# A change to a kernel

A Trainium2 kernel in raw Bass. Each change is traced through the code before it is run; then its result is given, and at the end why.

## The inputs

The reference program's inputs, by name, type and shape:

~~~text
x: float32 [4, 256, 256]
ctx_512: float32 [4, 256, 64]
L0_attn_Wq: float32 [256, 256]
L0_attn_bq: float32 [256]
L0_attn_Wk: float32 [256, 256]
L0_attn_bk: float32 [256]
L0_attn_Wv: float32 [256, 256]
L0_attn_bv: float32 [256]
L0_attn_Wo: float32 [256, 256]
L0_attn_bo: float32 [256]
L0_xattn_Wq: float32 [64, 64]
L0_xattn_Wk: float32 [64, 64]
L0_xattn_gamma_raw: float32 []
L0_ffn_router_w: float32 [8, 256]
L0_ffn_gate_up_proj: float32 [8, 256, 1024]
L0_ffn_down_proj: float32 [8, 512, 256]
L0_ffn_shared_gate_w: float32 [256, 512]
L0_ffn_shared_up_w: float32 [256, 512]
L0_ffn_shared_down_w: float32 [512, 256]
L1_attn_slope_rate: float32 [16, 1, 1]
L1_attn_w_qkv: float32 [6144, 256]
L1_attn_w_gate: float32 [2048, 256]
L1_attn_w_out: float32 [256, 2048]
L1_attn_norm_w: float32 [2048]
L1_xattn_W: float32 [1, 128]
L1_xattn_b: float32 [1]
L1_ffn_Wg: float32 [2, 256]
L1_ffn_W0a: float32 [512, 256]
L1_ffn_b0a: float32 [512]
L1_ffn_W0b: float32 [256, 512]
L1_ffn_b0b: float32 [256]
L1_ffn_W1a: float32 [512, 256]
L1_ffn_b1a: float32 [512]
L1_ffn_W1b: float32 [256, 512]
L1_ffn_b1b: float32 [256]
~~~

## The kernel

This version passes the check below. Parts that the changes do not touch are left out, as marked.

~~~python
from contextlib import ExitStack
import concourse.bass as bass
from concourse import mybir
from concourse.alu_op_type import AluOpType as ALU
ACT = mybir.ActivationFunctionType
F32 = mybir.dt.float32
F32R = mybir.dt.float32r
U32 = mybir.dt.uint32
I32 = mybir.dt.int32
X = mybir.AxisListType.X
P = 128
B, S, E = 4, 256, 256
T = B * S // P
TB = S // P
K = E // P
H0, D0 = 16, 16
HB = P // D0
C = 64
TOPK = int(S * 0.3)
NEXP, FI = 8, 512
FB = FI // P
NSLOT = T + NEXP - 1
# ... lines 23 to 28 stand in the diff
class Chain:
    def __init__(self, eng, sem, base=0):
        self.eng, self.sem, self.base, self.n = eng, sem, base, 0
    def __call__(self, ins):
        ins.then_inc(self.sem, 1)
        self.n += 1
        self.eng.wait_ge(self.sem, self.base + self.n)
def wait_past(eng, sem, value):
    if not isinstance(value, int) or value > 0:
        eng.wait_ge(sem, value)
def decoder(nc, a, sorted_in, sorted_out, out, STOP=9):
    ctx = ExitStack()
    with ctx:
        base = -(-nc.sbuf_base // 64) * 64
        cursor = [base]
        def sb(name, shape, dt=F32):
            n = 4
            for s in shape[1:]:
                n *= s
            at = cursor[0]
            cursor[0] = at + -(-n // 64) * 64
            assert cursor[0] <= nc.sbuf_usable_end, (name, cursor[0] - nc.sbuf_usable_end)
            return nc.alloc_sbuf_tensor_at(name, shape, dt, offset=at)
# ... lines 52 to 56 left out
        at_xn = cursor[0]
        xn = sb("xn", [P, T, E])
        at_xh = cursor[0]
        xh = sb("xh", [P, K, B * S], F32R)
        at_xl = cursor[0]
        xl = sb("xl", [P, K, B * S], F32R)
        ident = sb("ident", [P, P])
        before = sb("before", [P, P])
        ones = sb("ones", [P, P])
        headmask = sb("headmask", [P, HB])
# ... lines 67 to 74 left out
        top8 = sb("top8", [P, T, 8])
        nmax = sb("nmax", [P, PR, 2])
        psums = sb("psums", [P, 2, TB, H0])
        prec = sb("prec", [P, TB, H0])
        small_end = cursor[0] + 4096
        cursor[0] = small_end
        at_g = cursor[0]
        gu = sb("gu", [P, NEXP, K, 2 * FI])
        at_gu_tail = cursor[0] - 3 * K * 2 * FI * 4
        at_r = cursor[0]
        at_s = cursor[0]
        sgh, sgl, suh, sul = (sb(n, [P, K, FI], F32R) for n in ("sgh", "sgl", "suh", "sul"))
        at_c = cursor[0]
        qT = sb("qT", [P, K, B * S])
        kT = sb("kT", [P, K, B * S])
        v = sb("v", [P, T, E])
        awh = sb("awh", [P, 4, K, E], F32R)
        awl = sb("awl", [P, 4, K, E], F32R)
        alibi = sb("alibi", [P, H0, S])
        at_raw = cursor[0]
        aw = sb("aw", [P, 4, K, E])
        cursor[0] = at_raw
        on = sb("on", [P, TB, E])
# ... lines 98 to 104 stand in the diff
        tanh_sim = sb("tanh_sim", [P, TB, S])
        mask = sb("mask", [P, TB, S])
        span = mask[:, 0, :]
        adj_sum = sb("adj_sum", [P, TB, S])
# ... lines 109 to 118 stand in the diff
        head_raw = sb("head_raw", [P, 2, K, 3 * D1])
        v_raw = sb("v_raw", [P, K, 2 * D1])
        dn = sb("dn", [P, NEXP, FB, E])
        sd = sb("sd", [P, FB, E])
        hT = sb("hT", [P, FB, HALF])
        gate = sb("gate", [P, 2, HALF])
        xg = sb("xg", [P, 3, E])
        xgT = sb("xgT", [P, 2, K, P])
        rgate = sb("rgate", [P, 2, FI])
        rh = sb("rh", [P, 2, FI])
        rhT = sb("rhT", [P, 2, FB, P])
# ... lines 130 to 138 stand in the diff
        score = sb("score", [P, T])
        which = sb("which", [P, T])
        onehot = sb("onehot", [P, NEXP, T])
        upto = sb("upto", [P, NEXP, T])
        place = sb("place", [P, NEXP, T])
        ntiles = sb("ntiles", [P, NEXP])
        ends = sb("ends", [P, NEXP])
        starts = sb("starts", [P, NEXP])
        slotf = sb("slotf", [P, T])
        slot = sb("slot", [P, T], U32)
        cmp = sb("cmp", [P, NEXP, T])
        cmp2 = sb("cmp2", [1, NSLOT + 1, NEXP])
        tilef = sb("tilef", [1, NSLOT + 1])
        tile_expert = sb("tile_expert", [1, NSLOT + 1], I32)
        end_c = cursor[0]
        cursor[0] = at_yg
        lgT = sb("lgT", [NEXP, B * S])
        cursor[0] = at_s
# ... lines 157 to 160 left out
        cursor[0] = at_g
        heads = sb("heads", [P, H1, B * S])
        cursor[0] = at_c + K * 8 * D1 * 4
        decay = sb("decay", [P, H1, S + P])
        masked = sb("masked", [P, 2, TB, S + P])
        at_q = cursor[0]
# ... lines 167 to 172 left out
        cursor[0] = at_xn
        squares = sb("squares", [P, 2, HALF])
        square_sum = sb("square_sum", [P, 2, HALF])
        cursor[0] = at_q
# ... lines 177 to 184 left out
        assert cursor[0] <= at_q + 8 * B * S * 4
        cursor[0] = at_c + K * 8 * D1 * 4
        fb = sb("fb", [P, 2, FB, E])
        pair = sb("pair", [P, T, S])
        ctx2 = sb("ctx2", [C, B * S])
        ex = sb("ex", [C, 2])
        wj = sb("wj", [C, P])
        eb = sb("eb", [P, 1])
        si = sb("si", [P, T])
        assert cursor[0] <= at_q
        cursor[0] = at_g
        f0 = sb("f0", [P, 2, FB, S])
        f1 = sb("f1", [P, 2, FB, S])
        y0 = sb("y0", [P, TB, E])
        y1 = sb("y1", [P, TB, E])
        choice = sb("choice", [P, TB, 2])
        lg2 = sb("lg2", [P, TB, 2])
        cursor[0] = small_end - 2048
        rev = sb("rev", [P, NEXP])
# ... lines 204 to 209 stand in the diff
        rms = sb("rms", [P, T])
        rhalf = sb("rhalf", [P, T])
        x_in = [sem(f"x_in{b}") for b in range(B)]
        aw_in = [sem(f"aw_in{w}") for w in range(4)]
        ctx_in, small_in, shared_in = sem("ctx_in"), sem("small_in"), sem("shared_in")
        gu_in = sem("gu_in")
        consts, const_step = sem("consts"), sem("const_step")
        gam_step = sem("gam_step")
        span_ready, awh_ready, shared_hi = sem("span_ready"), sem("awh_ready"), sem("shared_hi")
        alibi_ready, aw_split, shared_split, bo_added = sem("alibi_ready"), sem("aw_split"), sem("shared_split"), sem("bo_added")
        ln_step = sem("ln_step")
        var_ready, rstd_ready, xn_ready = sem("var_ready"), sem("rstd_ready"), sem("xn_ready")
        xT_ready, xh_ready, xl_ready = sem("xT_ready"), sem("xh_ready"), sem("xl_ready")
        ctx_qk, ctx_qk_out, sim_ready, sim_out = sem("ctx_qk"), sem("ctx_qk_out"), sem("sim_ready"), sem("sim_out")
        q_ready, k_ready, v_ready = sem("q_ready"), sem("k_ready"), sem("v_ready")
        q_out, k_out, v_out = sem("q_out"), sem("k_out"), sem("v_out")
        qm_ready, s_ready, max_ready, p_ready = sem("qm_ready"), sem("s_ready"), sem("max_ready"), sem("p_ready")
        pT_ready, pT_out, pv_ready = sem("pT_ready"), sem("pT_out"), sem("pv_ready")
        o_out, oT_ready, oh_ready, ol_ready, wo_ready = (sem(n) for n in ("o_out", "oT_ready", "oh_ready", "ol_ready", "wo_ready"))
        epi_step, topk_step, tanh_ready, adj_ready, adjT_ready, adj_summed, mask_step = (
            sem(n) for n in ("epi_step", "topk_step", "tanh_ready", "adj_ready", "adjT_ready", "adj_summed", "mask_step"))
        ln3_step = sem("ln3_step")
        rw_in, sd_in, dn_in, zeroed = sem("rw_in"), sem("sd_in"), sem("dn_in"), sem("zeroed")
        lgT_out = sem("lgT_out")
        rw_split, logits_ready, route_step, top_ready, score_ready = (sem(n) for n in ("rw_split", "logits_ready", "route_step", "top_ready", "score_ready"))
# ... lines 235 to 246 left out
        v_in = sem("v_in")
        w_split, distance_ready, slopes_negated, powers_ready, decay_ready = (
            sem(n) for n in ("w_split", "distance_ready", "slopes_negated", "powers_ready", "decay_ready"))
        qd_ready, kd_ready, vd_ready, gd_ready = sem("qd_ready"), sem("kd_ready"), sem("vd_ready"), sem("gd_ready")
        qd_out, kd_out, vd_out, gd_out = sem("qd_out"), sem("kd_out"), sem("vd_out"), sem("gd_out")
        scores_ready, masked_ready, head_ready, head_out, squared, square_added = (
            sem(n) for n in ("scores_ready", "masked_ready", "head_ready", "head_out", "squared", "square_added"))
        wo_scaled, ms_ready, rms_step, rms_ready, y1_ready, y1_added = (
            sem(n) for n in ("wo_scaled", "ms_ready", "rms_step", "rms_ready", "y1_ready", "y1_added"))
        ex_ready, pair_ready, si_out, pair_out, fa_split, fg_split = (
            sem(n) for n in ("ex_ready", "pair_ready", "si_out", "pair_out", "fa_split", "fg_split"))
        fa_in = [sem(f"fa_in{i}") for i in range(2)]
        fg_in, facol_in = sem("fg_in"), sem("facol_in")
        ln45_step = sem("ln45_step")
        up_ready, f0_out, f1_out, f_ready, f_step, choice_step, x_final = (
# ... lines 262 to 269 stand in the diff
        SHARED_AT = (69, 73, 75, 77)
        SLOPES = [2.0 ** (-0.5 * (i + 1)) for i in range(H0)]
        def batch_at(n, offset):
            b, rest = divmod(n - offset, H0)
            return b - 1 if rest == 0 and 1 <= b <= B else None
        block = ctx.enter_context(nc.Block())
        def flat(ap):
            return ap.rearrange("p a b -> p (a b)")
        @block.sync
        def _(sp):
            xv = a["x"].rearrange("b (t p) e -> b p t e", p=P)
            sp.dma_start(ctxT[:], a["ctxT"]).then_inc(ctx_in, 16)
            sp.dma_start(xw[:], a["xw"]).then_inc(ctx_in, 16)
            for b in range(B):
                sp.dma_start(x[:, TB * b:TB * b + TB, :], xv[b]).then_inc(x_in[b], 16)
            for w in range(4):
                sp.dma_start(aw[:, w, :, :], a["aw"][w].rearrange("(k p) n -> p k n", p=P)).then_inc(aw_in[w], 16)
# ... lines 287 to 296 stand in the diff
            sp.dma_start(shared_raw[:, 1], a["su"].rearrange("(k p) n -> p k n", p=P)).then_inc(shared_in, 16)
            sp.wait_ge(consts, 1)
            for j in range(NSLOT):
# ... lines 300 to 307 stand in the diff
            def load_tile(j):
                wait_past(sp, xg_turned, j - 2)
                sp.dma_start(xg[:, j % 3, :], sorted_in[j * P:(j + 1) * P, :]).then_inc(xg_in[j % 3], 16)
            sp.wait_ge(scattered, 16 * T)
            for j in range(3):
                load_tile(j)
            for j in range(NSLOT):
                if j + 3 < NSLOT:
                    load_tile(j + 3)
                sp.wait_ge(y_out, j + 1)
                sp.dma_start(sorted_out[j * P:(j + 1) * P, :], yb[:, j % 2, :]).then_inc(y_stored[j % 2], 16)
            if STOP <= 3:
                sp.wait_ge(done, 1)
                sp.dma_start(out.rearrange("b (t p) e -> p (b t) e", p=P), x[:]).then_inc(out_done, 16)
                sp.wait_ge(out_done, 16)
                return
            sp.dma_start(slopes[:], a["slopes"].broadcast_to([P, H1])).then_inc(slopes_in, 16)
            sp.dma_start(nw[:], a["nw"]).then_inc(nw_in, 16)
            def load_head(h, i):
                if not isinstance(h, int) or h >= 2:
                    sp.wait_ge(w_split, h - 1)
                sp.dma_start(head_raw[:, i], a["heads"][ds(h, 1)].rearrange("o p k n -> p (o k) n")).then_inc(head_in[i], 16)
            def load_v(h):
# ... lines 331 to 333 left out
                sp.dma_start(v_raw[:], a["vpairs"][ds(pair_no, 1)].rearrange("o p k n -> p (o k) n")).then_inc(v_in, 16)
# ... lines 335 to 346 left out
            sp.dma_start(eb[:], a["eb"].broadcast_to([P, 1])).then_inc(late_in, 16)
# ... lines 348 to 356 left out
            sp.dma_start(fbrow[:], a["fbrow"].rearrange("(o r) n -> o r n", o=1).broadcast_to([P, 2, E])).then_inc(facol_in, 16)
# ... lines 358 to 368 left out
        def _(pool):
            step = Chain(pool, const_step)
            step(pool.memset(ones[:], 1.0))
            pool.memset(mhalf[:], -0.5)
            pool.memset(zero_row[:], 0.0)
            pool.affine_select(ident[:], ones[:], [[-1, P]], ALU.is_equal, 0.0, base=0, channel_multiplier=1)
            step(pool.memset(headmask[:], -1.0 / D0 ** 0.5))
            step(pool.affine_select(headmask[:], headmask[:], [[-D0, HB]], ALU.is_ge, 0.0, base=0, channel_multiplier=1))
            pool.affine_select(headmask[:], headmask[:], [[D0, HB]], ALU.is_ge, 0.0, base=D0 - 1, channel_multiplier=-1)
            pool.iota(rev[:], [[-1, NEXP]], base=NEXP, channel_multiplier=0, allow_small_or_imprecise_dtypes=True)
            pool.iota(steps128[:], [[P, T]], base=0, channel_multiplier=0, allow_small_or_imprecise_dtypes=True)
            pool.iota(tile_no[:], [[1, NSLOT + 1]], base=0, channel_multiplier=0, allow_small_or_imprecise_dtypes=True)
            step(pool.memset(notfirst[:], 1.0))
            pool.memset(notfirst[:, :, 0:1], 0.0)
            pool.affine_select(before[:], ones[:], [[1, P]], ALU.is_gt, 0.0, base=0, channel_multiplier=-1)\
                .then_inc(consts, 1)
            step(pool.iota(span[:], [[-1, S]], base=P, channel_multiplier=1, allow_small_or_imprecise_dtypes=True))
            pool.affine_select(span[:], span[:], [[-1, S]], ALU.is_ge, BIG, base=P, channel_multiplier=1)\
                .then_inc(span_ready, 1)
            def root(n, slot):
                pool.wait_ge(var_ready, n + 1)
                pool.tensor_tensor(rstd[:, slot], ve[:, slot], mhalf[:], ALU.pow).then_inc(rstd_ready, 1)
            root(0, 0)
            root(1, 1)
            root(2, 0)
            root(3, 1)
# ... lines 395 to 400 stand in the diff
                if part == 0:
                    pool.tensor_tensor(hi[:, k], shared_raw[:, w, k], ones[:, 0:1].broadcast_to([P, FI]), ALU.mult)\
                        .then_inc(shared_hi, 1)
                else:
                    pool.wait_ge(shared_hi, w * K + K)
                    pool.tensor_tensor(lo[:, k], shared_raw[:, w, k], hi[:, k].bitcast(F32), ALU.subtract)\
                        .then_inc(shared_split, 1)
            def roots_of(b, n):
                pool.wait_ge(var_ready, b * 2 + B + 1 + n)
                pool.tensor_tensor(rstd[:, 0], ve[:, 0], mhalf[:], ALU.pow).then_inc(rstd_ready, 1)
            for n in range(STEPS + TAIL):
                b, h = divmod(n, H0)
# ... lines 413 to 427 stand in the diff
                        split_shared(h // 2)
# ... lines 429 to 437 stand in the diff
                pool.wait_ge(xs_ready, t + 1)
                pool.indirect_dma_start(out=sorted_in, out_offset=bass.IndirectOffsetOnAxis(ap=slot[:, t:t + 1], axis=0),
                                        in_=xn[:, t, :], in_offset=None).then_inc(scattered, 16)
            for i in range(2):
                pool.wait_ge(y_stored[i], 16 * ((NSLOT + 1 - i) // 2))
            for t in range(T):
                pool.indirect_dma_start(out=yg[:, t, :], out_offset=None, in_=sorted_out,
                                        in_offset=bass.IndirectOffsetOnAxis(ap=slot[:, t:t + 1], axis=0))\
                    .then_inc(yg_in[t // TB], 16)
            if STOP <= 3:
                return
            pool.wait_ge(y_ready, NSLOT)
            pool.iota(distance[:, 0:S], [[1, S]], base=0, channel_multiplier=-1, allow_small_or_imprecise_dtypes=True)
            step(pool.iota(distance[:, S:S + P], [[1, P]], base=0, channel_multiplier=-1, allow_small_or_imprecise_dtypes=True))
            pool.tensor_scalar(distance[:], distance[:], 0.0, None, ALU.max).then_inc(distance_ready, 1)
            for b in range(B):
                root(3 * B + b, b % 2)
            def split_head(h, i):
# ... lines 456 to 462 left out
                pool.tensor_tensor(wh[:, i].rearrange("p k n -> p (k n)"), head_raw[:, i].rearrange("p k n -> p (k n)"),
                                   ones[:, 0:1].broadcast_to([P, K * 3 * D1]), ALU.mult).then_inc(whi_ready, 1)
                pool.wait_ge(whi_ready, h + 1)
                pool.tensor_tensor(wl[:, i], head_raw[:, i], wh[:, i].bitcast(F32), ALU.subtract).then_inc(w_split, 1)
            def split_v(h):
# ... lines 468 to 470 left out
                pool.tensor_tensor(vh[:].rearrange("p k n -> p (k n)"), v_raw[:].rearrange("p k n -> p (k n)"),
                                   ones[:, 0:1].broadcast_to([P, K * 2 * D1]), ALU.mult).then_inc(vhi_ready, 2)
                pool.wait_ge(vhi_ready, h + 2)
                pool.tensor_tensor(vl[:], v_raw[:], vh[:].bitcast(F32), ALU.subtract).then_inc(v_split, 2)
            def add_squares(h):
                for half in range(2):
                    pool.wait_ge(squared, 2 * h + half + 1)
                    pool.tensor_tensor(square_sum[:, half], square_sum[:, half], squares[:, half], ALU.add)\
# ... lines 479 to 483 left out
            pool.affine_select(decay[:, :, 0:S], decay[:, :, 0:S], [[0, H1], [1, S]], ALU.is_ge, 0.0, base=0, channel_multiplier=-1)
            pool.affine_select(decay[:, :, S:S + P], decay[:, :, S:S + P], [[0, H1], [1, P]], ALU.is_ge, 0.0, base=0,
                               channel_multiplier=-1).then_inc(decay_ready, 1)
            pool.wait_ge(xl_ready, 3 * B)
            step(pool.memset(square_sum[:], 0.0))
            pool.wait_ge(wo_in, 16)
            pool.wait_ge(nw_in, 16)
            step(pool.tensor_scalar(nw[:], nw[:], 0.5, None, ALU.mult))
            pool.tensor_tensor(wo[:], wo[:], nw[:].unsqueeze(2).broadcast_to([P, H1, E]), ALU.mult).then_inc(wo_scaled, 1)
# ... lines 493 to 509 left out
            for i in range(2):
                pool.wait_ge(fa_in[i], 16)
                step(pool.tensor_copy(fah[:, i], fa[:, i]))
                pool.tensor_tensor(fal[:, i], fa[:, i], fah[:, i].bitcast(F32), ALU.subtract).then_inc(fa_split, 1)
            if STOP == 4:
                return
            for b in range(B):
                root(4 * B + 2 * b, b % 2)
                root(4 * B + 2 * b + 1, b % 2)
                if b == 0 and STOP > 5:
                    pool.wait_ge(fg_in, 16)
                    step(pool.tensor_copy(fgh[:], fg[:]))
                    pool.tensor_tensor(fgl[:], fg[:], fgh[:].bitcast(F32), ALU.subtract).then_inc(fg_split, 1)
        @block.vector
        def _(dve):
            ln = Chain(dve, ln_step)
            def norm_stats(link, src, slot, n_sem=var_ready):
                for t in range(TB):
                    last = dve.bn_stats(stats[:, slot, t, :], src[t])
                link(last)
                for t in range(TB):
                    last = dve.bn_aggr(mv[:, slot, t, :], stats[:, slot, t, :])
                link(last)
                dve.tensor_scalar(ve[:, slot, :], mv[:, slot, :, 1], EPS, None, ALU.add).then_inc(var_ready, 1)
            def normalise(dst, src, slot):
                for t in range(TB):
                    last = dve.tensor_scalar(dst[t], src[t], mv[:, slot, t, 0:1], rstd[:, slot, t:t + 1],
                                             ALU.subtract, ALU.mult)
                return last
            def tiles(buf, b):
                return [buf[:, TB * b + t, :] for t in range(TB)]
            def low_part(n, b):
# ... lines 542 to 563 stand in the diff
                    norm_stats(ln, tiles(x, b), b % 2)
                if b >= 1:
                    dve.wait_ge(rstd_ready, b)
                    normalise(tiles(xn, b - 1), tiles(x, b - 1), (b - 1) % 2).then_inc(xn_ready, TB)
            dve.wait_ge(small_in, 48)
            low_part(0, 0)
# ... lines 570 to 576 stand in the diff
            gs = Chain(dve, gam_step, 1)
            dve.wait_ge(gam_step, 1)
            gs(dve.tensor_scalar(gam[:, 1:2], gam[:, 1:2], 1.0, None, ALU.add))
            gs(dve.reciprocal(gam[:, 2:3], gam[:, 1:2]))
            dve.tensor_scalar(gam[:, 1:2], gam[:, 2:3], -1.0, 1.0, ALU.mult, ALU.add)
            gs(dve.tensor_scalar(gam[:, 3:4], gam[:, 2:3], 0.25, None, ALU.mult))
            def sparse_adjacency(b):
                at = (TOPK - 1) % 8
                dve.wait_ge(topk_step, (b + 1) * TOPK_LINKS)
                for t in range(TB):
                    last = dve.tensor_scalar(mask[:, t, :], sim[:, ds(b * TB + t, 1), :], top8[:, b * TB + t, at:at + 1], None,
                                             ALU.is_ge)
                last.then_inc(mask_step, 1)
                dve.wait_ge(mask_step, b + 1)
                dve.wait_ge(tanh_ready, b + 1)
                dve.scalar_tensor_tensor(flat(adj[:]), flat(tanh_sim[:]), 1.0, flat(mask[:]), ALU.add, ALU.mult)\
                    .then_inc(adj_ready, 1)
            def epilogue(b, part, link):
                xb = x[:, ds(b * TB, TB), :]
                if part == 0:
                    dve.wait_ge(p_ready, b * H0 + H0)
                    link(dve.reciprocal(prec[:], psums[:, b % 2]))
                    dve.wait_ge(pv_ready, b * H0 + H0)
                    dve.tensor_tensor(on[:].rearrange("p t (h d) -> p (t h) d", h=H0),
                                      ps[4 + b % 2][:].rearrange("p (a d) -> p a d", d=D0),
                                      flat(prec[:]).unsqueeze(2).broadcast_to([P, TB * H0, D0]),
                                      ALU.mult).then_inc(o_out, 1)
                elif part == 1:
                    dve.wait_ge(oh_ready, b + 1)
                    dve.tensor_tensor(flat(ol[:]), ps[7][:], flat(oh[:]).bitcast(F32), ALU.subtract).then_inc(ol_ready, 1)
                elif part == "adjacency":
# ... lines 608 to 614 stand in the diff
                    norm_stats(link, [x[:, ds(b * TB + t, 1), :] for t in range(TB)], 0)
                elif part == 3:
                    dve.wait_ge(rstd_ready, b * 2 + B + 1)
                    link(normalise([on[:, t, :] for t in range(TB)], [x[:, ds(b * TB + t, 1), :] for t in range(TB)], 0))
                    link(dve.scalar_tensor_tensor(xb, on[:], gam[:, 1:2], xb, ALU.mult, ALU.add))
                    link(dve.scalar_tensor_tensor(xb, adj_sum[:], gam[:, 3:4], xb, ALU.mult, ALU.add))
                    norm_stats(link, [x[:, ds(b * TB + t, 1), :] for t in range(TB)], 0)
                else:
                    dve.wait_ge(rstd_ready, b * 2 + B + 2)
                    normalise([xn[:, ds(b * TB + t, 1), :] for t in range(TB)],
                              [x[:, ds(b * TB + t, 1), :] for t in range(TB)], 0).then_inc(xn_ready, TB)
            def shared_hidden(i):
                dve.wait_ge(sgate_ready, i + 1)
                wait_past(dve, sdown_ready, (i // FB) * 2)
                dve.tensor_tensor(hT[:, i % FB, :], ps[2 + 2 * (i % 2)][:], gate[:, i % 2, :], ALU.mult)\
                    .then_inc(sh_ready, 1)
            def shared_added(b):
                dve.wait_ge(sdown_ready, b + 1)
                dve.tensor_tensor(x[:, TB * b:TB * b + TB, :], ps[5 + b % 2][:].rearrange("p (t e) -> p t e", t=TB),
                                  x[:, TB * b:TB * b + TB, :], ALU.add).then_inc(sdown_added, 1)
            link = Chain(dve, epi_step)
            for n in range(STEPS + TAIL):
                b, h = divmod(n, H0)
                for offset, part in ((6, 0), (9, 1), (11, "adjacency"), (13, 2), (15, 3), (17, 4)):
                    if batch_at(n, offset) is not None:
                        epilogue(batch_at(n, offset), part, link)
                if batch_at(n, 21) is not None:
                    low_part(B + batch_at(n, 21), batch_at(n, 21))
                if n in SHARED_AT:
                    shared_hidden(SHARED_AT.index(n))
                if n >= STEPS:
                    continue
                dve.wait_ge(s_ready, n + 1)
                wait_past(dve, pT_ready, n - PR + 1)
                if b == 0:
                    dve.wait_ge(alibi_ready, h + 1)
                bank = ps[SCORE_BANKS[n % 3]]
                dve.tensor_tensor_reduce(pr[:, n % PR, 0:P], bank[:, 0:P], alibi[:, h, P:2 * P], 1.0, 3.0e38,
                                         ALU.add, ALU.min, nmax[:, n % PR, 0:1])
                dve.tensor_tensor_reduce(pr[:, n % PR, P:3 * P], bank[:, P:3 * P], alibi[:, h, :], 1.0, 3.0e38,
# ... lines 655 to 661 stand in the diff
            dve.tensor_copy(lgT[:, HALF:2 * HALF], ps[7][0:NEXP, :]).then_inc(lgT_out, 1)
            link = Chain(dve, route_step)
            dve.wait_ge(logits_ready, 2)
            link(dve.tensor_copy(lg[:], ps[0][:, 0:T * NEXP].rearrange("p (t e) -> p t e", t=T)))
            dve.tensor_reduce(toplg[:], lg[:], X, ALU.max).then_inc(top_ready, 1)
            dve.wait_ge(top_ready, 1)
            link(dve.tensor_tensor(hit[:], lg[:], toplg[:].unsqueeze(2).broadcast_to([P, T, NEXP]), ALU.is_equal))
            link(dve.tensor_tensor(hit[:], hit[:], rev[:].unsqueeze(1).broadcast_to([P, T, NEXP]), ALU.mult))
            link(dve.tensor_reduce(which[:], hit[:], X, ALU.max))
            dve.tensor_tensor(onehot[:].rearrange("p e t -> p t e"), rev[:].unsqueeze(1).broadcast_to([P, T, NEXP]),
                              which[:].unsqueeze(2).broadcast_to([P, T, NEXP]), ALU.is_equal).then_inc(onehot_ready, 1)
            dve.wait_ge(counts_ready, 1)
            total = ps[0][:, 128:128 + T * NEXP]
            link(dve.tensor_tensor_scan(flat(upto[:]), flat(notfirst[:]), total, 0.0, ALU.mult, ALU.add))
            link(dve.tensor_tensor(flat(place[:]), flat(upto[:]), total, ALU.subtract))
            link(dve.tensor_tensor(flat(place[:]), ps[0][:, 64:64 + T * NEXP], flat(place[:]), ALU.add))
            link(dve.tensor_tensor(cmp[:], upto[:, :, T - 1:T].broadcast_to([P, NEXP, T]),
                                   steps128[:].unsqueeze(1).broadcast_to([P, NEXP, T]), ALU.is_gt))
            link(dve.tensor_reduce(ntiles[:], cmp[:], X, ALU.add))
            link(dve.tensor_tensor_scan(ends[:], ones[:, 0:NEXP], ntiles[:], 0.0, ALU.mult, ALU.add))
            link(dve.tensor_tensor(starts[:], ends[:], ntiles[:], ALU.subtract))
            link(dve.scalar_tensor_tensor(place[:], starts[:].unsqueeze(2).broadcast_to([P, NEXP, T]), float(P), place[:],
                                          ALU.mult, ALU.add))
            link(dve.tensor_tensor(place[:], place[:], onehot[:], ALU.mult))
            link(dve.tensor_reduce(slotf[:], place[:].rearrange("p e t -> p t e"), X, ALU.add))
            dve.tensor_copy(slot[:], slotf[:]).then_inc(slot_ready, 1)
            link(dve.tensor_tensor(cmp2[:], ends[0:1, :].unsqueeze(1).broadcast_to([1, NSLOT + 1, NEXP]),
                                   tile_no[:].unsqueeze(2).broadcast_to([1, NSLOT + 1, NEXP]), ALU.is_le))
            link(dve.tensor_reduce(tilef[:], cmp2[:], X, ALU.add))
# ... lines 691 to 722 left out
            def add_routed(b):
                dve.wait_ge(yg_in[b], 16 * TB)
                dve.wait_ge(sdown_added, b + 1)
                dve.tensor_tensor(x[:, TB * b:TB * b + TB, :], x[:, TB * b:TB * b + TB, :],
                                  yg[:, TB * b:TB * b + TB, :], ALU.add).then_inc(yg_added, 1)
# ... lines 728 to 736 left out
            def mask_scores(h, i):
                for p in range(2):
                    dve.wait_ge(scores_ready, 2 * h + p + 1)
                    wait_past(dve, head_ready, 2 * h + p - 1)
                    dve.tensor_tensor(masked[:, p], banks[:, 4:6, 0:S + P],
                                      decay[:, ds(h, 1), :].broadcast_to([P, TB, S + P]), ALU.mult).then_inc(masked_ready, 1)
            def gate_head(h, i):
                dve.wait_ge(gd_out, h + 1)
                for p in range(2):
                    dve.wait_ge(head_ready, 2 * h + p + 1)
                    dve.scalar_tensor_tensor(heads[:, ds(h, 1), p * HALF:(p + 1) * HALF], gd[:, i, p * HALF:(p + 1) * HALF],
                                             1.0, ps[6 + p][:], ALU.add, ALU.mult).then_inc(head_out, 1)
# ... lines 749 to 760 left out
            dve.tensor_scalar(ms[:], ps[2][:, 0:T], 1.0 / (H1 * D1), 1e-6, ALU.mult, ALU.add).then_inc(rms_step, 1)
# ... lines 762 to 764 left out
            dve.tensor_scalar(si[:], ps[3][:, 0:T], eb[:, 0:1], None, ALU.add).then_inc(si_out, 1)
            dve.wait_ge(rms_ready, 1)
            l45 = Chain(dve, ln45_step)
            def add_linear(b):
                dve.wait_ge(y1_ready, b + 1)
                for t in range(TB):
                    last = dve.scalar_tensor_tensor(x[:, TB * b + t, :], ps[b % 2][:, t * E:(t + 1) * E],
                                                    rms[:, TB * b + t:TB * b + t + 1], x[:, TB * b + t, :], ALU.mult, ALU.add)
# ... lines 773 to 779 left out
            def add_pair(b):
# ... lines 781 to 783 left out
                l45(dve.scalar_tensor_tensor(xb, xn[:, TB * b:TB * b + TB, :], 1.0 - 0.6, xb, ALU.mult, ALU.add))
                dve.wait_ge(pair_out, TB * b + TB)
                l45(dve.scalar_tensor_tensor(xb, pair[:, TB * b:TB * b + TB, :], 0.6, xb, ALU.mult, ALU.add))
# ... lines 787 to 795 left out
            def relu_hidden(b):
                dve.wait_ge(up_ready, 2 * b + 2)
                wait_past(dve, f_ready, 2 * b - 2)
                for m in range(FB):
                    last = dve.tensor_scalar(f1[:, b % 2, m, :], ps[4 + m // 2][:, (m % 2) * S:(m % 2 + 1) * S],
                                             facol[:, FB + m:FB + m + 1], 0.0, ALU.add, ALU.max)
                last.then_inc(f1_out, 1)
            def combine(b):
                link = Chain(dve, f_step, 3 * b)
                dve.wait_ge(f_ready, 2 * b + 2)
                brow2 = fbrow[:, 0:1, :].broadcast_to([P, TB, E]), fbrow[:, 1:2, :].broadcast_to([P, TB, E])
                link(dve.tensor_tensor(y0[:], ps[2][:].rearrange("p (t e) -> p t e", t=TB), brow2[0], ALU.add))
                link(dve.tensor_tensor(y1[:], ps[3][:].rearrange("p (t e) -> p t e", t=TB), brow2[1], ALU.add))
                for t in range(TB):
                    last = dve.scalar_tensor_tensor(x[:, TB * b + t, :], y0[:, t, :], choice[:, t, 0:1],
                                                    x[:, TB * b + t, :], ALU.mult, ALU.add)
                link(last)
                for t in range(TB):
                    last = dve.scalar_tensor_tensor(x[:, TB * b + t, :], y1[:, t, :], choice[:, t, 1:2],
                                                    x[:, TB * b + t, :], ALU.mult, ALU.add)
                last.then_inc(x_final, 1)
            def choose(b):
# ... lines 818 to 822 left out
                ch(dve.tensor_scalar(choice[:, :, 1:2], choice[:, :, 0:1], -1.0, 1.0, ALU.mult, ALU.add))
# ... lines 824 to 841 left out
        def _(act):
# ... lines 843 to 846 left out
            def distances(first, last):
                for h in range(first, last):
# ... lines 849 to 862 left out
            def project_out(b):
                for bank, s_in, dst, s_out, col in ((0, q_ready, qT, q_out, 0), (1, k_ready, kT, k_out, K)):
                    act.wait_ge(s_in, b + 1)
                    for k in range(K):
                        last = act.activation(dst[:, k, b * S:(b + 1) * S], ps[bank][:, k * S:(k + 1) * S], ACT.Identity,
# ... lines 868 to 870 left out
            for i in range(B):
                act.wait_ge(sim_ready, i + 1)
                act.activation(sim[:, TB * i:TB * i + TB, :], ps[3 + i][:].rearrange("p (t s) -> p t s", t=TB), ACT.Copy,
# ... lines 874 to 879 left out
            distances(8, H0)
# ... lines 881 to 887 left out
            for n in range(STEPS + TAIL):
                b, h = divmod(n, H0)
# ... lines 890 to 906 left out
                if n < STEPS and h == 8:
                    wait_past(act, adj_ready, b)
                    act.activation(tanh_sim[:], sim[:, ds(b * TB, TB), :], ACT.Tanh, scale=0.5).then_inc(tanh_ready, 1)
# ... lines 910 to 1014 left out
        def _(pe):
            def product3(dst, lh, ll, rh, rl, first, last):
                pe.matmul(dst, lh, rh, start=first, stop=False)
# ... lines 1018 to 1032 left out
            def project(b):
                pe.wait_ge(xl_ready, b + 1)
                cols = slice(b * S, (b + 1) * S)
                for w, bank, s_ready_, s_free in ((0, 0, q_ready, q_out), (1, 1, k_ready, k_out)):
                    pe.wait_ge(aw_split, w + 1)
                    wait_past(pe, s_free, b)
                    for m in range(K):
                        mc = slice(m * P, (m + 1) * P)
                        for k in range(K):
                            last = product3(ps[bank][:, m * S:(m + 1) * S], awh[:, w, k, mc], awl[:, w, k, mc],
# ... lines 1043 to 1054 left out
            for t in range(T):
                mm = pe.matmul(ps[3 + t // TB][:, (t % TB) * S:(t % TB + 1) * S], cQ[:, t * P:(t + 1) * P],
                               cK[:, (t // TB) * S:(t // TB + 1) * S], start=True, stop=True)
                if t % TB == TB - 1:
                    mm.then_inc(sim_ready, 1)
# ... lines 1060 to 1074 left out
                for i in range(TB):
                    for j in range(TB):
                        last = pe.transpose(ps[7][:, (i * TB + j) * P:(i * TB + j + 1) * P],
                                            adj[:, j, i * P:(i + 1) * P], ident[:])
                last.then_inc(adjT_ready, 1)
            def heads_out(b):
                pe.wait_ge(adj_summed, b + 1)
                for t in range(TB):
                    for k in range(K):
                        tc = slice(t * P, (t + 1) * P)
                        last = product3(ps[7][:, t * E:(t + 1) * E], oh[:, k, tc], ol[:, k, tc],
                                        awh[:, 3, k, :], awl[:, 3, k, :], k == 0, k == K - 1)
                last.then_inc(wo_ready, 1)
            def scores(n):
                b, h = divmod(n, H0)
# ... lines 1090 to 1097 stand in the diff
                wait_past(pe, pT_out, n - 1)
                for i in range(3):
                    last = pe.transpose(ps[2 + n % 2][:, i * P:(i + 1) * P], pr[:, n % PR, i * P:(i + 1) * P], ident[:])
                last.then_inc(pT_ready, 1)
            def values(n):
                b, h = divmod(n, H0)
                pe.wait_ge(pT_out, n + 1)
                if h == 0:
                    wait_past(pe, o_out, b - 1)
                c0, bank = h * D0, ps[4 + b % 2]
                pe.matmul(bank[:, c0:c0 + D0], prT[:, n % 2, 0:P], v[:, ds(b * TB, 1), c0:c0 + D0],
                          start=True, stop=True)
                pe.matmul(bank[:, E + c0:E + c0 + D0], prT[:, n % 2, P:2 * P], v[:, ds(b * TB, 1), c0:c0 + D0],
                          start=True, stop=False)
                pe.matmul(bank[:, E + c0:E + c0 + D0], prT[:, n % 2, 2 * P:3 * P], v[:, ds(b * TB + 1, 1), c0:c0 + D0],
# ... lines 1113 to 1117 left out
            def shared_up(i):
                half, m = divmod(i, FB)
                cols, mc = slice(half * HALF, (half + 1) * HALF), slice(m * P, (m + 1) * P)
                wait_past(pe, sh_ready, i - 1)
                for bank, hi, lo in ((1, sgh, sgl), (2, suh, sul)):
                    for k in range(K):
                        last = product3(ps[bank + 2 * (i % 2)][:], hi[:, k, mc], lo[:, k, mc], xh[:, k, cols], xl[:, k, cols],
# ... lines 1125 to 1158 left out
            pe.wait_ge(rw_split, 1)
            pe.wait_ge(xl_ready, 2 * B)
            for half in range(2):
                cols = slice(half * HALF, (half + 1) * HALF)
                for k in range(K):
                    last = product3(ps[7 * half][0:NEXP, :], rwh[:, k, :], rwl[:, k, :], xh[:, k, cols], xl[:, k, cols],
# ... lines 1165 to 1184 left out
            def gate_up(j):
# ... lines 1186 to 1190 left out
                for bank in range(2):
                    for k in range(K):
                        last = pe.matmul(ps[1 + 4 * (j % 2) + bank][:], xgT[:, j % 2, k, :], gu[:, ds(e, 1), k, bank * FI:(bank + 1) * FI],
# ... lines 1194 to 1202 left out
            def down(j, e):
                pe.wait_ge(rhT_out, j + 1)
                wait_past(pe, y_out, j)
                for m in range(FB):
                    last = pe.matmul(ps[4][:, 0:E], rhT[:, j % 2, m, :], dn[:, ds(e, 1), m, :], start=(m == 0), stop=(m == FB - 1))
# ... lines 1208 to 1210 left out
            pe.wait_ge(gu_in, 16 * NEXP)
# ... lines 1212 to 1380 left out
def kernel(**inputs):
# ... lines 1382 to 1391 left out
    arrays = {
# ... lines 1393 to 1399 left out
        "rw": g["L0_ffn_router_w"].T.reshape(K, P, NEXP).transpose(1, 0, 2),
        "gu": g["L0_ffn_gate_up_proj"],
# ... lines 1402 to 1427 left out
~~~

## The check

Each version is built for the chip and then run in the instruction-level simulator with its race detector on. The run must end, and the outputs must be finite and agree with the reference within bounds. A version can fail by a data race, a semaphore race, a deadlock, NaN or inf, wrong values, a read of memory that it has not written, or a refusal by the build. The simulator fills memory that was never written with NaN and refuses most reads of bytes that still belong to an earlier tile.

## Change 1, to the kernel above

~~~diff
--- before.py
+++ after.py
@@ -23,6 +23,7 @@
 HALF = B * S // 2
 H1, D1 = 16, 128
 PR = 6
+QM = 4
 BIG = 1e30
 EPS = 1e-5
 ds = bass.ds
@@ -98,7 +99,6 @@
         oh = sb("oh", [P, K, S], F32R)
         ol = sb("ol", [P, K, S], F32R)
         adj = sb("adj", [P, TB, S])
-        qm = sb("qm", [P, 2, S])
         pr = sb("pr", [P, PR, 3 * P])
         prT = sb("prT", [P, 2, 3 * P])
         work = sb("work", [P, TB, S])
@@ -109,10 +109,13 @@
         brow = sb("brow", [P, 2, E])
         cursor[0] = at_gu_tail
         sim = sb("sim", [P, T, S])
+        at_ctx = cursor[0]
         ctxT = sb("ctxT", [C, B * S])
         xw = sb("xw", [C, 2, C])
         cQ = sb("cQ", [C, B * S])
         cK = sb("cK", [C, B * S])
+        cursor[0] = at_ctx
+        qm = sb("qm", [P, QM, S])
         cursor[0] = at_xh
         shared_raw = sb("shared_raw", [P, 2, K, FI])
         cursor[0] = at_c
@@ -130,9 +133,6 @@
         yb = sb("yb", [P, 2, E])
         at_yg = cursor[0]
         yg = sb("yg", [P, T, E])
-        rw = sb("rw", [P, K, NEXP])
-        rwh = sb("rwh", [P, K, NEXP], F32R)
-        rwl = sb("rwl", [P, K, NEXP], F32R)
         lg = sb("lg", [P, T, NEXP])
         hit = sb("hit", [P, T, NEXP])
         toplg = sb("toplg", [P, T])
@@ -204,6 +204,9 @@
         steps128 = sb("steps128", [P, T])
         notfirst = sb("notfirst", [P, NEXP, T])
         tile_no = sb("tile_no", [1, NSLOT + 1])
+        rw = sb("rw", [P, K, NEXP])
+        rwh = sb("rwh", [P, K, NEXP], F32R)
+        rwl = sb("rwl", [P, K, NEXP], F32R)
         slopes = sb("slopes", [P, H1])
         nw = sb("nw", [P, H1])
         ms = sb("ms", [P, T])
@@ -262,8 +265,9 @@
             sem(n) for n in ("up_ready", "f0_out", "f1_out", "f_ready", "f_step", "choice_step", "x_final"))
         done, out_done = sem("done"), sem("out_done")
         ROUNDS = -(-TOPK // 8)
-        TOPK_LINKS = TB * (2 * ROUNDS - 1)
-        TOPK_DONE = (10, 20, 27, 34, 40)
+        TOPK_PARTS = 2 * ROUNDS - 1
+        TOPK_LINKS = TB * TOPK_PARTS
+        TOPK_DONE = (24, 42, 55, 66, 76)
         STEPS = B * H0
         TAIL = 22
         SCORE_BANKS = (0, 1, 6)
@@ -287,10 +291,8 @@
             sp.dma_start(bcol[:], a["abcol"]).then_inc(small_in, 16)
             sp.dma_start(brow[:], a["abrow"].rearrange("(o r) n -> o r n", o=1).broadcast_to([P, 2, E])).then_inc(small_in, 16)
             sp.dma_start(gam[:, 0:1], a["gamma"].broadcast_to([P, 1])).then_inc(small_in, 16)
+            sp.dma_start(rw[:], a["rw"]).then_inc(rw_in, 16)
             for e in range(NEXP - 3):
-                sp.dma_start(gu[:, e], a["gu"][e].rearrange("(k p) n -> p k n", p=P)).then_inc(gu_in, 16)
-            sp.wait_ge(sim_ready, B)
-            for e in range(NEXP - 2, NEXP):
                 sp.dma_start(gu[:, e], a["gu"][e].rearrange("(k p) n -> p k n", p=P)).then_inc(gu_in, 16)
             sp.wait_ge(v_ready, B)
             sp.dma_start(shared_raw[:, 0], a["sg"].rearrange("(k p) n -> p k n", p=P)).then_inc(shared_in, 16)
@@ -300,8 +302,8 @@
                 sp.dma_start(sorted_in[j * P:(j + 1) * P, :], zero_row[:]).then_inc(zeroed, 16)
             sp.wait_ge(wo_ready, B)
             sp.wait_ge(adj_summed, B)
-            sp.dma_start(gu[:, NEXP - 3], a["gu"][NEXP - 3].rearrange("(k p) n -> p k n", p=P)).then_inc(gu_in, 16)
-            sp.dma_start(rw[:], a["rw"]).then_inc(rw_in, 16)
+            for e in range(NEXP - 3, NEXP):
+                sp.dma_start(gu[:, e], a["gu"][e].rearrange("(k p) n -> p k n", p=P)).then_inc(gu_in, 16)
             sp.dma_start(sd[:], a["sd"].rearrange("(f p) n -> p f n", p=P)).then_inc(sd_in, 16)
             for e in range(NEXP):
                 sp.dma_start(dn[:, e], a["dn"][e].rearrange("(f p) n -> p f n", p=P)).then_inc(dn_in, 16)
@@ -395,6 +397,9 @@
             for w in range(4):
                 pool.wait_ge(awh_ready, w + 1)
                 pool.tensor_tensor(awl[:, w], aw[:, w], awh[:, w].bitcast(F32), ALU.subtract).then_inc(aw_split, 1)
+            pool.wait_ge(rw_in, 16)
+            step(pool.tensor_copy(rwh[:], rw[:]))
+            pool.tensor_tensor(rwl[:], rw[:], rwh[:].bitcast(F32), ALU.subtract).then_inc(rw_split, 1)
             def split_shared(i):
                 w, part, k = i // (2 * K), i // K % 2, i % K
                 hi, lo = ((sgh, sgl), (suh, sul))[w]
@@ -413,15 +418,15 @@
                 if n < STEPS:
                     if h == 0:
                         pool.wait_ge(q_out, b + 1)
-                    wait_past(pool, s_ready, n - 1)
-                    pool.tensor_tensor(qm[:, n % 2, :], qT[:, h // HB, ds(b * S, S)],
+                    wait_past(pool, s_ready, n - QM + 1)
+                    pool.tensor_tensor(qm[:, n % QM, :], qT[:, h // HB, ds(b * S, S)],
                                        headmask[:, h % HB:h % HB + 1].broadcast_to([P, S]), ALU.mult)\
                         .then_inc(qm_ready, 1)
-                    if h == 3:
+                    if h in (5, 7):
+                        t = TB * b + (h - 5) // 2
                         pool.wait_ge(small_in, 48)
                         pool.wait_ge(xn_ready, TB * (b + 1))
-                        pool.tensor_tensor(x[:, TB * b:TB * b + TB, :], x[:, TB * b:TB * b + TB, :],
-                                           brow[:, 1:2, :].broadcast_to([P, TB, E]), ALU.add).then_inc(bo_added, 1)
+                        pool.tensor_tensor(x[:, t, :], x[:, t, :], brow[:, 1, :], ALU.add).then_inc(bo_added, 1)
                     if b == 1 and h == 0:
                         pool.wait_ge(shared_in, 32)
                     if b == 1 and h % 2 == 0:
@@ -429,9 +434,6 @@
                 for offset in (15, 17):
                     if batch_at(n, offset) is not None:
                         roots_of(batch_at(n, offset), offset // 17)
-            pool.wait_ge(rw_in, 16)
-            step(pool.tensor_copy(rwh[:], rw[:]))
-            pool.tensor_tensor(rwl[:], rw[:], rwh[:].bitcast(F32), ALU.subtract).then_inc(rw_split, 1)
             pool.wait_ge(zeroed, 16 * NSLOT)
             pool.wait_ge(slot_ready, 1)
             for t in range(T):
@@ -542,22 +544,21 @@
                 dve.wait_ge(xh_ready, n + 1)
                 dve.tensor_tensor(xl[:, :, b * S:(b + 1) * S], ps[7][:].rearrange("p (k s) -> p k s", k=K),
                                   xh[:, :, b * S:(b + 1) * S].bitcast(F32), ALU.subtract).then_inc(xl_ready, 1)
-            def topk_round(b, r):
-                base = b * TOPK_LINKS + 2 * TB * r
+            def topk_part(b, r):
+                base = b * TOPK_LINKS + TB * r
                 if r == 0:
                     dve.wait_ge(sim_out, b + 1)
-                wait_past(dve, topk_step, base)
                 for j in range(TB):
-                    left = sim[:, b * TB + j, :] if r == 0 else work[:, j, :]
-                    dve.max(top8[:, b * TB + j, :], left).then_inc(topk_step, 1)
-                if r < ROUNDS - 1:
-                    for j in range(TB):
-                        left = sim[:, b * TB + j, :] if r == 0 else work[:, j, :]
-                        dve.wait_ge(topk_step, base + 1 + j)
+                    left = sim[:, b * TB + j, :] if r < 2 else work[:, j, :]
+                    if r % 2 == 0:
+                        wait_past(dve, topk_step, base if j == 0 else 0)
+                        dve.max(top8[:, b * TB + j, :], left).then_inc(topk_step, 1)
+                    else:
+                        dve.wait_ge(topk_step, base - 1 + j)
                         dve.match_replace(work[:, j, :], top8[:, b * TB + j, :], left, -3.0e38).then_inc(topk_step, 1)
-            def topk_rounds(first, last):
+            def topk_parts(first, last):
                 for r in range(first, last):
-                    topk_round(*divmod(r, ROUNDS))
+                    topk_part(*divmod(r, TOPK_PARTS))
             for b in range(B + 1):
                 if b < B:
                     dve.wait_ge(x_in[b], 16)
@@ -570,7 +571,7 @@
             for b in range(B):
                 if b + 1 < B:
                     low_part(b + 1, b + 1)
-                topk_rounds(TOPK_DONE[0] * b // B, TOPK_DONE[0] * (b + 1) // B)
+                topk_parts(TOPK_DONE[0] * b // B, TOPK_DONE[0] * (b + 1) // B)
                 dve.wait_ge(v_ready, b + 1)
                 dve.tensor_tensor(v[:, TB * b:TB * b + TB, :], ps[2][:].rearrange("p (t e) -> p t e", t=TB),
                                   brow[:, 0:1, :].broadcast_to([P, TB, E]), ALU.add).then_inc(v_out, 1)
@@ -608,7 +609,7 @@
                     dve.wait_ge(adjT_ready, b + 1)
                     dve.tensor_tensor(flat(adj_sum[:]), ps[7][:], flat(adj[:]), ALU.add).then_inc(adj_summed, 1)
                 elif part == 2:
-                    dve.wait_ge(bo_added, b + 1)
+                    dve.wait_ge(bo_added, TB * (b + 1))
                     dve.wait_ge(wo_ready, b + 1)
                     ins = dve.tensor_tensor(xb, ps[7][:].rearrange("p (t e) -> p t e", t=TB), xb, ALU.add)
                     link(ins)
@@ -655,7 +656,7 @@
                                          ALU.add, ALU.min, nmax[:, n % PR, 1:2]).then_inc(max_ready, 1)
                 if h < H0 - 2:
                     first, n_rounds = TOPK_DONE[b], TOPK_DONE[b + 1] - TOPK_DONE[b]
-                    topk_rounds(first + n_rounds * h // (H0 - 2), first + n_rounds * (h + 1) // (H0 - 2))
+                    topk_parts(first + n_rounds * h // (H0 - 2), first + n_rounds * (h + 1) // (H0 - 2))
                 elif h == H0 - 2:
                     sparse_adjacency(b)
             dve.wait_ge(logits_ready, 1)
@@ -1090,8 +1091,8 @@
                 pe.wait_ge(qm_ready, n + 1)
                 wait_past(pe, max_ready, n - 2)
                 bank = ps[SCORE_BANKS[n % 3]]
-                pe.matmul(bank[:, 0:P], qm[:, n % 2, 0:P], kT[:, h // HB, ds(b * S, P)], start=True, stop=True)
-                pe.matmul(bank[:, P:3 * P], qm[:, n % 2, P:2 * P], kT[:, h // HB, ds(b * S, S)],
+                pe.matmul(bank[:, 0:P], qm[:, n % QM, 0:P], kT[:, h // HB, ds(b * S, P)], start=True, stop=True)
+                pe.matmul(bank[:, P:3 * P], qm[:, n % QM, P:2 * P], kT[:, h // HB, ds(b * S, S)],
                           start=True, stop=True).then_inc(s_ready, 1)
             def turn_probs(n):
                 pe.wait_ge(p_ready, n + 1)
~~~

### Trace

1. The hunks in order.
   - QM = 4 is added.
   - `qm` leaves the attention layout, so `pr`, `prT`, `work`, `tanh_sim`, `mask`, `adj_sum` and `brow` move down. It is laid as [P, 4, S] over `ctxT`, in the tail of `gu`.
   - `rw`, `rwh`, `rwl` move from behind `yg` to the area at `small_end - 2048`, so `lg` to `tile_expert` move down.
   - Top-k is cut into TOPK_PARTS, with a new TOPK_DONE.
   - SP loads `rw` early, loads `gu` experts 0-4 early and 5-7 late, and drops the `sim_ready` wait.
   - Pool splits `rw` earlier, rotates `qm` by 4, and makes the `bo` add in two pieces.
   - DVE gets `topk_part` and waits `bo_added` at TB * (b + 1).
   - PE reads `qm[:, n % QM]`.

2. Bytes in the gu tail. The tail is 3*2*1024*4 = 24576, holding experts 5, 6, 7. `sim` is 8*256*4 = 8192, then `ctxT` 4096, `xw` 512, `cQ` 4096, `cK` 4096, for a total of 20992. `qm` is 4*256*4 = 4096 from `at_ctx`, exactly the bytes of `ctxT`. It touches neither `sim` nor `xw`, `cQ` or `cK`.

3. Can Pool write `qm` while PE still reads `ctxT`? The first write follows `pool.wait_ge(q_out, b + 1)`. ACT raises `q_out` only after `act.wait_ge(s_in, b + 1)`, where PE raised `q_ready`. The ctxT matmuls feed `cQ` and `cK`, which the sim matmuls read, and ACT waits `sim_ready` for those. The ctxT matmuls and the calls of `project` and `project_out` are left out. In the printed order the sim copies precede the later projections, and the Trainium skill's TensorE page says matmuls complete in program order. The printed chain orders the reads before the write.

4. Rotation of `qm`. Trip n writes slot n % 4, last read by scores(n - 4). That read is complete when s_ready reaches n - 3, and `wait_past(pool, s_ready, n - QM + 1)` asks n - 3. n = 0..3 ask nothing, n = 4 asks 1, n = 31 asks 28, n = 63 asks 60. `s_ready` is raised by the second matmul, after both reads. PE waits `qm_ready` at n + 1 and uses the same index.

5. Late `gu` loads. Five plus three DMAs make 8, and PE waits `16 * NEXP`. Experts 5-7 overwrite `sim` and `qm`, so who still reads them? SP waits `wo_ready` B and `adj_summed` B. The fourth `wo_ready` comes from heads_out(3), which needs the probabilities of all 16 heads and so follows scores(63). The fourth `adj_summed` follows adjacency(3), which waited `mask_step` and `tanh_ready`, the last reads of `sim`. Experts 0-4 end at `at_gu_tail`. The removed `sp.wait_ge(sim_ready, B)` guarded only experts 6 and 7, now behind the stronger waits; the `shared_raw` load keeps its own `v_ready` wait.

6. The shifted attention layout, relative to `at_c`. `qT`, `kT`, `v`, `awh`, `awl` take 40960 and `alibi` 16384, giving `at_raw` 57344. Raw `aw` covers 57344-65536, as do `on`, `oh`, `ol`, `adj`. Does `pr` now fall on `aw`? It starts at 65536, so it just clears it. Then `pr` ends at 74752, `prT` 77824, `work` 79872, `tanh_sim` 81920, `mask` 83968, `adj_sum` 86016, `brow` 88064.

7. The later layout over those bytes. `head_raw` 6144, `v_raw` 8192, `dn` 40960, `sd` 45056, `hT` 53248, `gate` 57344, `xg` 60416, `xgT` 62464, `rgate` 66560, `rh` 70656, `rhT` 74752, `yb` 76800, `yg` 84992 (ends). `dn`, `sd`, `hT` and `gate` overlay only unmoved buffers. `lg` now begins at 84992, inside `adj_sum`, and `upto` at 85952 reaches into `brow`.
   - `adj_sum` is last read by DVE in part 3 of batch 3 with `link(...)`, which waits before DVE goes on, and `lg` is written after the loop.
   - `brow` is last read by Pool in the bo add. DVE waited `bo_added` at 8 in part 2 of batch 3, before `upto`.
   - `lgT` at 76800-80896 covers part of `prT`, `work` and `tanh_sim`. Its data needs all of `xl_ready` 2*B, which follows epilogue(3), hence values(63) and adjacency(3).

8. The small area. `rev` 64, `steps128` 64, `notfirst` 256, `tile_no` 64, the three rw buffers 192, then `slopes`, `nw`, `ms`, `rms`, `rhalf` 320, sum 960 of 2048. No printed allocation shares it.

9. `rw` order. SP issues its DMA with no wait before it, and Pool waits `rw_in` 16. `step(...)` completes `rwh` before the subtract, and `rw_split` 1 releases PE. Does moving a `step` call disturb a count? No other `step` lies in the crossed loop, so the numbers stay. The operands are SBUF on Pool as before. The wait cannot close a cycle, because the DMA depends on nothing.

10. Top-k counts. TOPK = 76, ROUNDS = 10, TOPK_PARTS = 19, TOPK_LINKS = 38, and B*19 = 76, the last entry of TOPK_DONE.
    - r = 0: max from `sim`, with the j = 0 wait at 38b (skipped for b = 0). Counts go to 38b + 2.
    - r = 1: base 38b + 2; j = 0 waits 38b + 1, j = 1 waits 38b + 2, each the max of its row. It reads `sim` and writes `work`.
    - r = 2: base 38b + 4; the j = 0 wait covers both replaces, so the waitless j = 1 is covered too. It reads `work`.
    - r = 18: base 38b + 36, max only, to 38b + 38.

    Does r = 1 of the next batch overwrite `work` under the last max? The r = 0 wait at 38(b+1) already drained it. `top8` rows are overwritten only after the replace that read them was waited for.

11. Is each batch done before its adjacency? 42 >= 19, 55 >= 38, 66 >= 57, 76 >= 76. At h = 13 the slice ends at n_rounds*14//14, and adjacency is at h = 14. The prologue runs slices 0-6, 6-12, 12-18, 18-24, so part 19 in the fourth slice waits `sim_out` 2. By then DVE has delivered `xl_ready` 4 and `v_out` 3. ACT's copy needs `sim_ready` 2 from an early PE loop. Lines 874 to 879 are left out, but no printed line makes this depend on later DVE work.

12. The bo add. h = 5 gives t = TB*b, h = 7 gives TB*b + 1, so two increments per batch and 8 in all. DVE asks 2, 4, 6, 8. Shapes are [P, 256] for all three operands. Pool waits `xn_ready` TB*(b+1), so the initial normalise has read `x`. Batch 0 needs it at DVE n = 29, long after Pool n = 7.

13. Can Pool's longer lead deadlock with the roots? At n = 31 Pool waits `var_ready` after asking `s_ready` 28. DVE's part 2 at n = 29 needs bo and wo only, and its score trips need qm already issued. No cycle arises. Pool's lead over PE is at most four slots.

14. Weighing. Counts, offsets and waits all agree. The riskiest new access is `qm` over `ctxT` and under the late `gu` loads. It is closed by `pool.wait_ge(q_out, b + 1)` in front and `sp.wait_ge(wo_ready, B)` behind. The remaining doubt sits in left-out ACT and PE lines. The forecast is that this version passes.

Verdict before the run: it passes the check (chance of passing: 88 in 100).

### Result

The version passed the check.

## Why change 1 passed

A near version failed with a data race:

~~~text
RaceCondition: Single-core race (core 0)
READ(adj_sum_90) without proper synchronization with prior op WRITE(rw_112) that updates rw_in to 16, but this READ only waited on rw_in >= 0. The prior op is SDMA packets on HWDGE queue of SP (qSPDynamicHW) engines 0,1,2,3,4,5,6,7,8,9,10,11,12,13,14,15 (#38 on engine 0).
Prior Instruction I-223 :  SP DMACopy out=[dt.float32@rw_112_set:[[16, 128], [1, 16]]] in=[dt.float32@in_rw_set:[[16, 128], [1, 16]]] queue=qSPDynamicHW mode=Copy oob_is_err=True cce_op=AluOpType.bypass single_packet=False ant_dge_precooked=True  update:S[rw_in]+=16
[cut]
~~~

From that version to this one (the hunks that bear on the fault; 2 others are left out):

~~~diff
--- before.py
+++ after.py
@@ -134,7 +134,4 @@
         at_yg = cursor[0]
         yg = sb("yg", [P, T, E])
-        rw = sb("rw", [P, K, NEXP])
-        rwh = sb("rwh", [P, K, NEXP], F32R)
-        rwl = sb("rwl", [P, K, NEXP], F32R)
         lg = sb("lg", [P, T, NEXP])
         hit = sb("hit", [P, T, NEXP])
@@ -208,4 +205,7 @@
         notfirst = sb("notfirst", [P, NEXP, T])
         tile_no = sb("tile_no", [1, NSLOT + 1])
+        rw = sb("rw", [P, K, NEXP])
+        rwh = sb("rwh", [P, K, NEXP], F32R)
+        rwl = sb("rwl", [P, K, NEXP], F32R)
         slopes = sb("slopes", [P, H1])
         nw = sb("nw", [P, H1])
@@ -292,4 +292,5 @@
             sp.dma_start(brow[:], a["abrow"].rearrange("(o r) n -> o r n", o=1).broadcast_to([P, 2, E])).then_inc(small_in, 16)
             sp.dma_start(gam[:, 0:1], a["gamma"].broadcast_to([P, 1])).then_inc(small_in, 16)
+            sp.dma_start(rw[:], a["rw"]).then_inc(rw_in, 16)
             for e in range(NEXP - 3):
                 sp.dma_start(gu[:, e], a["gu"][e].rearrange("(k p) n -> p k n", p=P)).then_inc(gu_in, 16)
@@ -304,5 +305,4 @@
             for e in range(NEXP - 3, NEXP):
                 sp.dma_start(gu[:, e], a["gu"][e].rearrange("(k p) n -> p k n", p=P)).then_inc(gu_in, 16)
-            sp.dma_start(rw[:], a["rw"]).then_inc(rw_in, 16)
             sp.dma_start(sd[:], a["sd"].rearrange("(f p) n -> p f n", p=P)).then_inc(sd_in, 16)
             for e in range(NEXP):
~~~

The place most likely to break is `adj_sum`. With `qm` out of the attention layout, it spans 83968 to 86016 bytes from `at_c`. `yg` ends at 84992, so in the near version `rw` took the 64 bytes at 84992, inside `adj_sum`.

There SP issued the `rw` load after `sp.wait_ge(wo_ready, B)` and `sp.wait_ge(adj_summed, B)`. `adj_summed` marks the write of `adj_sum`, not its last read. DVE reads it later, in part 3: `link(dve.scalar_tensor_tensor(xb, adj_sum[:], gam[:, 3:4], xb, ALU.mult, ALU.add))`. Nothing orders that read with the DMA. The message names this pair, READ(adj_sum_90) and WRITE(rw_112), with `rw_in >= 0` as the only wait. The DVE line is inferred as the only printed read.

The passing version puts `rw`, `rwh` and `rwl` after `cursor[0] = small_end - 2048`, where 960 of 2048 bytes are used and no printed buffer shares them. So the load needs no wait. `lg` now starts at 84992, but DVE writes it itself, after the linked read has completed.

In the kernel before the change, `qm` stood 2048 bytes ahead, so 84992 lay in `mask`. Its last read precedes `adj_ready`, and the `adj_summed` wait covered it.

The deciding rule is in the code and the message: before a load overwrites bytes that another engine still reads, a wait must cover the last reader of the bytes, not merely their writer.

On a chip. No chip run of this version is shown, and a pass in the simulator leaves that open.

The trace in hindsight. The forecast was right. Steps 7 to 9 decided it: `lg` over `adj_sum` is closed by the DVE `link`, the small area holds 960 of 2048 bytes, and `rw` arrives with nothing to wait for. Step 7 found that the bytes at 84992 lie in `adj_sum`, yet did not say that `rw` left there would have raced. Step 3 rested on left-out calls of `project` and `project_out`, and step 11 on left-out ACT lines. The run settles both doubts for the simulator only.

To carry over. When removing a buffer shifts an overlaid layout, recompute which old buffer each later DMA target now covers, and check that the DMA's waits follow the last read of those bytes and not merely their write.
